# Second layer norm's gamma and beta moved from GpSimd to fused VectorE instructions, with the semaphores around `yg`, `y` and `rs` rearranged

A Trainium2 kernel in raw Bass, reviewed for correctness before it was run.

## The reference

~~~python
import numpy as np
import jax
import jax.numpy as jnp
def _softmax(x, axis=-1):
    return jax.nn.softmax(x, axis=axis)
def _gelu(x):
    return jax.nn.gelu(x, approximate=True)
def _silu(x):
    return jax.nn.silu(x)
def _sigmoid(x):
    return jax.nn.sigmoid(x)
def _layernorm(x, axis=-1, eps=1e-05):
    m = jnp.mean(x, axis=axis, keepdims=True)
    v = jnp.var(x, axis=axis, keepdims=True)
    return (x - m) / jnp.sqrt(v + eps)
def _scatter_add(tgt, idx, src, axis=0):
    return tgt.at[idx].add(src)
def _segment_sum(src, seg, n):
    return jax.ops.segment_sum(src, seg, n)
kernel_name = 'mk_cond_seq_d2_seqx_r4_c9cc2d'
def setup_inputs(seed: int=0):
    np.random.seed(seed)
    _w = jnp.asarray
    def _rec_inputs():
        import jax
        import jax.numpy as jnp
        _rk = jax.random.key(seed)
        x = -0.0002928 + 1 * jax.random.normal(jax.random.fold_in(_rk, 1), (128, 64, 256), jnp.float32)
        _lenS = 64 - jax.random.randint(jax.random.fold_in(_rk, 7), (128,), 0, max(1, 64 // 4) + 1, jnp.int32)
        _lenS2 = 64 - jax.random.randint(jax.random.fold_in(_rk, 8), (128,), 0, max(1, 64 // 4) + 1, jnp.int32)
        itok_B_0_7 = jax.random.randint(jax.random.fold_in(_rk, 11), (128,), 0, 8, jnp.int32)
        itok_B_0_15 = jax.random.randint(jax.random.fold_in(_rk, 12), (128,), 0, 16, jnp.int32)
        return (x, itok_B_0_7, itok_B_0_15)
    x, itok_B_0_7, itok_B_0_15 = _rec_inputs()
    def _L0_cond_setup():
        import jax, jax.numpy as jnp
        import numpy as np
        E, H, I = (8, 256, 1024)
        B, S = (4, 256)
        LN_EPS = 1e-12
        key = jax.random.key(seed)
        ks = jax.random.split(key, 8)
        x = jax.random.normal(ks[0], (B, S, H), dtype=jnp.float32)
        expert_idx = jax.random.randint(ks[1], (B,), 0, E, dtype=jnp.int64)
        Wi = jax.random.normal(ks[2], (E, H, I), dtype=jnp.float32) * 0.02
        bi = jnp.zeros((E, I), dtype=jnp.float32)
        Wo = jax.random.normal(ks[3], (E, I, H), dtype=jnp.float32) * 0.02
        bo = jnp.zeros((E, H), dtype=jnp.float32)
        gamma = jnp.ones((E, H), dtype=jnp.float32)
        beta = jnp.zeros((E, H), dtype=jnp.float32)
        return {'input_tensor': x, 'expert_idx': expert_idx, 'Wi': Wi, 'bi': bi, 'Wo': Wo, 'bo': bo, 'gamma': gamma, 'beta': beta}
    _L0_cond_all = _L0_cond_setup()
    _L0_cond_in = {k: v for k, v in _L0_cond_all.items() if k in ('Wi', 'bi', 'Wo', 'bo', 'gamma', 'beta')}
    del _L0_cond_all
    def _L1_cond_setup():
        import jax, jax.numpy as jnp
        import numpy as np
        B, S, D = (32, 256, 256)
        A = 64
        E = 16
        LN_EPS = 1e-05
        key = jax.random.key(seed)
        ks = jax.random.split(key, 10)
        s = lambda fan_in: 1.0 / np.sqrt(fan_in)
        return {'hidden_states': jax.random.normal(ks[0], (B, S, D), dtype=jnp.float32), 'domain_id': jax.random.randint(ks[1], (B,), 0, E, dtype=jnp.int64), 'down_W': jax.random.uniform(ks[2], (A, D), jnp.float32, -s(D), s(D)), 'down_b': jax.random.uniform(ks[3], (A,), jnp.float32, -s(D), s(D)), 'up_W': jax.random.uniform(ks[4], (D, A), jnp.float32, -s(A), s(A)), 'up_b': jax.random.uniform(ks[5], (D,), jnp.float32, -s(A), s(A)), 'expert_W': jax.random.uniform(ks[6], (E, A, A), jnp.float32, -s(A), s(A)), 'expert_b': jax.random.uniform(ks[7], (E, A), jnp.float32, -s(A), s(A)), 'domain_emb': jax.random.normal(ks[8], (E, A), dtype=jnp.float32), 'ln_gamma': jnp.ones((D,), jnp.float32), 'ln_beta': jnp.zeros((D,), jnp.float32)}
    _L1_cond_all = _L1_cond_setup()
    _L1_cond_in = {k: v for k, v in _L1_cond_all.items() if k in ('down_W', 'down_b', 'up_W', 'up_b', 'expert_W', 'expert_b', 'domain_emb', 'ln_gamma', 'ln_beta')}
    del _L1_cond_all
    return {'x': x, 'itok_B_0_7': itok_B_0_7, 'itok_B_0_15': itok_B_0_15, 'L0_cond_Wi': _L0_cond_in['Wi'], 'L0_cond_bi': _L0_cond_in['bi'], 'L0_cond_Wo': _L0_cond_in['Wo'], 'L0_cond_bo': _L0_cond_in['bo'], 'L0_cond_gamma': _L0_cond_in['gamma'], 'L0_cond_beta': _L0_cond_in['beta'], 'L1_cond_down_W': _L1_cond_in['down_W'], 'L1_cond_down_b': _L1_cond_in['down_b'], 'L1_cond_up_W': _L1_cond_in['up_W'], 'L1_cond_up_b': _L1_cond_in['up_b'], 'L1_cond_expert_W': _L1_cond_in['expert_W'], 'L1_cond_expert_b': _L1_cond_in['expert_b'], 'L1_cond_domain_emb': _L1_cond_in['domain_emb'], 'L1_cond_ln_gamma': _L1_cond_in['ln_gamma'], 'L1_cond_ln_beta': _L1_cond_in['ln_beta']}
def reference(x, itok_B_0_7, itok_B_0_15, L0_cond_Wi, L0_cond_bi, L0_cond_Wo, L0_cond_bo, L0_cond_gamma, L0_cond_beta, L1_cond_down_W, L1_cond_down_b, L1_cond_up_W, L1_cond_up_b, L1_cond_expert_W, L1_cond_expert_b, L1_cond_domain_emb, L1_cond_ln_gamma, L1_cond_ln_beta):
    import jax
    import jax.numpy as jnp
    def _L0_cond_ref(input_tensor, expert_idx, Wi, bi, Wo, bo, gamma, beta):
        import jax, jax.numpy as jnp
        import numpy as np
        E, H, I = (8, 256, 1024)
        B, S = (4, 256)
        LN_EPS = 1e-12
        Wi_b = Wi[expert_idx]
        bi_b = bi[expert_idx]
        Wo_b = Wo[expert_idx]
        bo_b = bo[expert_idx]
        g_b = gamma[expert_idx]
        be_b = beta[expert_idx]
        h = jax.nn.gelu(jnp.einsum('bsh,bhi->bsi', input_tensor, Wi_b) + bi_b[:, None, :], approximate=False)
        o = jnp.einsum('bsi,bih->bsh', h, Wo_b) + bo_b[:, None, :]
        r = o + input_tensor
        mu = jnp.mean(r, axis=-1, keepdims=True)
        var = jnp.mean(jnp.square(r - mu), axis=-1, keepdims=True)
        y = (r - mu) * jax.lax.rsqrt(var + LN_EPS)
        return y * g_b[:, None, :] + be_b[:, None, :]
    def _L1_cond_ref(hidden_states, domain_id, down_W, down_b, up_W, up_b, expert_W, expert_b, domain_emb, ln_gamma, ln_beta):
        import jax, jax.numpy as jnp
        import numpy as np
        B, S, D = (32, 256, 256)
        A = 64
        E = 16
        LN_EPS = 1e-05
        residual = hidden_states
        hidden = jnp.einsum('bsd,ad->bsa', hidden_states, down_W) + down_b
        hidden = jax.nn.gelu(hidden, approximate=False)
        valid = (domain_id >= 0) & (domain_id < E)
        idx = jnp.clip(domain_id, 0, E - 1)
        Wsel = expert_W[idx]
        bsel = expert_b[idx]
        expert_out = jnp.einsum('bsa,boa->bso', hidden, Wsel) + bsel[:, None, :]
        domain_output = jnp.where(valid[:, None, None], expert_out, hidden)
        hidden = domain_output + domain_emb[idx][:, None, :]
        hidden = jnp.einsum('bsa,da->bsd', hidden, up_W) + up_b
        x = hidden + residual
        mu = jnp.mean(x, axis=-1, keepdims=True)
        var = jnp.mean(jnp.square(x - mu), axis=-1, keepdims=True)
        return (x - mu) * jax.lax.rsqrt(var + LN_EPS) * ln_gamma + ln_beta
    x = _L0_cond_ref(x, itok_B_0_7, L0_cond_Wi, L0_cond_bi, L0_cond_Wo, L0_cond_bo, L0_cond_gamma, L0_cond_beta)
    x = _L1_cond_ref(x, itok_B_0_15, L1_cond_down_W, L1_cond_down_b, L1_cond_up_W, L1_cond_up_b, L1_cond_expert_W, L1_cond_expert_b, L1_cond_domain_emb, L1_cond_ln_gamma, L1_cond_ln_beta)
    return x
_drawn_inputs = setup_inputs
def setup_inputs(seed=0):
    import zlib
    import numpy as np
    out = dict(_drawn_inputs(seed))
    spreads = {'L0_cond_bi': (0.0, 0.1),
     'L0_cond_bo': (0.0, 0.1),
     'L0_cond_gamma': (1.0, 0.2),
     'L0_cond_beta': (0.0, 0.1),
     'L1_cond_ln_gamma': (1.0, 0.2),
     'L1_cond_ln_beta': (0.0, 0.1)}
    factors = {'L1_cond_down_b': 8.0}
    for name, (base, spread) in spreads.items():
        noise = np.random.default_rng([zlib.crc32(name.encode()), seed]).standard_normal(out[name].shape)
        drawn = base * np.exp(spread * noise) if base else spread * noise
        out[name] = jnp.asarray(drawn.astype(out[name].dtype))
    for name, factor in factors.items():
        out[name] = (out[name] * factor).astype(out[name].dtype)
    return out
~~~

## The kernel before

This version passed the check below.

Parts that the change does not touch are left out, as marked.

~~~python
import concourse.bass as bass
from concourse import mybir
from contextlib import ExitStack
B, S, D = 128, 64, 256
E0, I = 8, 1024
E1, A = 16, 64
P = 128
KD, KI = D // P, I // P
TILES = B // 2 + E0 // 2
SLOTS = 2 * TILES
ENTRIES = E1 + 2
WCH, NCH = 512, 8
CHUNKS = E0 * NCH
QC = WCH // 2
FIRST_CHUNKS = NCH
SLOTS_W = 4
XS, HS, WS = 8.0, 8.0, 512.0
AS, CS = 8.0, 512.0
EPS0, EPS1 = 1e-12, 1e-5
LEAD = NCH
STEPS = TILES + 5
GROUP, PARTS = 32, 3
IDX_SP = 0
IDX_PE = IDX_SP + 6 * STEPS
IDX_EXP = IDX_PE + 4 * STEPS + 3
IDX_CHUNK = IDX_EXP + TILES + 2
IDX_LEN = IDX_CHUNK + E0
def build(nc, t):
    fp32, f16, i32 = mybir.dt.float32, mybir.dt.float16, mybir.dt.int32
    ALU, ACT, AX = mybir.AluOpType, mybir.ActivationFunctionType, mybir.AxisListType
    ctx = ExitStack()
    with ctx:
        def sb(name, shape, dt=fp32):
            return ctx.enter_context(nc.sbuf_tensor(name, shape, dt))
        def pb(name, shape):
            return ctx.enter_context(nc.psum_tensor(name, shape, fp32))
        def sem(name):
            return ctx.enter_context(nc.semaphore(name))
        W = [sb(f"W{c}", [P, E0, 2, 2, QC], f16) for c in range(NCH)]
        w_flat = [w[:, :, :, :, :].rearrange("p e u r q -> p (e u r q)") for w in W]
        PLACE = 2 * WCH
# ... lines 42 to 45 left out
        lng = sb("lng", [P, D])
        lnb = sb("lnb", [P, D])
        upT = sb("upT", [P, D])
        downT = sb("downT", [P, KD, 2, A])
# ... lines 50 to 65 left out
        st1 = sb("st1", [P, 9])
        mv = sb("mv", [P, 2, 2])
        rs = sb("rs", [P, 2])
        z1 = sb("z1", [P, D])
        gb_tile = sb("gb_tile", [P, 2 * KD])
        yT = sb("yT", [P, KD, P])
        sel_tile = sb("sel_tile", [P, 4, P], f16)
        yg = sb("yg", [P, 2, D])
        a1 = sb("a1", [P, P])
        a1s = sb("a1s", [P, 2, P], f16)
# ... lines 76 to 83 left out
        def early(c, *shape):
            n = shape[0] if len(shape) == 1 else shape[0] * shape[1]
            a = home(c, E0 - 1)[:, taken[c]:taken[c] + n]
            taken[c] += n
            return a if len(shape) == 1 else a.rearrange("p (a b) -> p a b", b=shape[1])
        ew = [early(0, E1 // 2, A), early(1, E1 // 2, A)]
        wt = [early(2, 8, A), yg[:, :, :].rearrange("p a (b c) -> p (a b) c", c=A)]
        embb = early(3, 4, GROUP)
        oh_all = early(3, 4, GROUP)
# ... lines 93 to 140 left out
        g_in = sem("g_in")
        ln_in = sem("ln_in")
        first_in = [sem(f"first_in{n}") for n in range(FIRST_CHUNKS)]
        w_in = [sem(f"w_in{n}") for n in range(SLOTS_W)]
# ... lines 145 to 147 left out
        CHUNK_READY, FIRST_READY, SRC_READY, TILE_READY, ALL_READY = 1, 2, 3, 4, 5
# ... lines 149 to 168 left out
        b_ready = sem("b_ready")
        bo_ready = sem("bo_ready")
        parts_ready = sem("parts_ready")
        sel_ready = sem("sel_ready")
        c_round = sem("c_round")
        c_copied = sem("c_copied")
        c_hi = sem("c_hi")
        c_plain_hi = sem("c_plain_hi")
        c_plain = sem("c_plain")
        w_first_hi = sem("w_first_hi")
        w_first = sem("w_first")
        w_hi = sem("w_hi")
        w_lo = sem("w_lo")
        xhi_done = sem("xhi_done")
        x_split = sem("x_split")
        bi_done = sem("bi_done")
        s1_half = sem("s1_half")
        gelu_half = sem("gelu_half")
        hhi_half = sem("hhi_half")
        hlo_half = sem("hlo_half")
        s2_done = sem("s2_done")
        r1_done = sem("r1_done")
        st1_done = sem("st1_done")
        mv1_done = sem("mv1_done")
        rs_done = sem("rs_done")
        z1_done = sem("z1_done")
        tr_done = sem("tr_done")
        gb_done = sem("gb_done")
        yT_done = sem("yT_done")
        yg_done = sem("yg_done")
        down_done = sem("down_done")
        a1_done = sem("a1_done")
        a1_hi = sem("a1_hi")
        a1_lo = sem("a1_lo")
        sel_done = sem("sel_done")
        up_done = sem("up_done")
        r2_done = sem("r2_done")
        st2_done = sem("st2_done")
        mv2_done = sem("mv2_done")
        z2_done = sem("z2_done")
        zg_done = sem("zg_done")
        y_done = sem("y_done")
        block = ctx.enter_context(nc.Block())
        def need(eng, s, value):
            if isinstance(value, int) and value <= 0:
                return
            eng.wait_ge(s, value)
        def index(eng, at, top):
            return nc.values_load(idx[0:1, bass.ds(at, 1)], engines=[eng.engine], min_val=0, max_val=top,
                                  skip_runtime_bounds_check_because="the sorting clips every index")
        def indices(eng, at, count, top):
            return nc.values_load_multi_w_load_instructions(
                idx[0:1, bass.ds(at, count)], engines=[eng.engine], min_val=0, max_val=top,
                skip_runtime_bounds_check_because="the sorting clips every index")[1]
        HALF = [slice(0, A), slice(A, 2 * A)]
        def own(parts_n):
            return a1_own[P - parts_n:P, :].rearrange("p (b s) -> p b s", s=S)[:, 0:4:3, :]
        def exists(i):
            return not isinstance(i, int) or 0 <= i < TILES
        def run(eng, step, unroll=4, ahead=0):
            lead, mid = LEAD - ahead, CHUNKS - FIRST_CHUNKS - ahead
            for i in range(lead):
                j = i + ahead
                step(i, i % 2, i % 4, (j % NCH, (j + FIRST_CHUNKS) // NCH, j % SLOTS_W))
            tail = mid + (TILES - 2 - mid) // 4 * 4
            for begin, end, weights, times in ((lead, mid, True, unroll), (mid, tail, False, 4)):
                with eng.Fori(0, (end - begin) // times) as n:
                    i = eng.snap(n * times + begin)
                    for q in range(times):
                        step(i + q, q % 2, (begin + q) % 4,
                             (q, n + (FIRST_CHUNKS + LEAD) // NCH, (LEAD + q) % SLOTS_W) if weights else False)
            for i in range(tail, STEPS):
                step(i, i % 2, i % 4, False)
        def loads(i, parity, each):
            n = 16 * each
            return ((i - parity) // 2 + 1) * n if isinstance(i, int) else (i - parity) * (n // 2) + n
        def w_loads(i, slot_n):
            if isinstance(i, int):
                return 16 * ((i - slot_n) // SLOTS_W + 1)
            return (i - slot_n) * (16 // SLOTS_W) + 16
        FIRST_ORDER = (0, 2, 1, 3, 4, 5, 6, 7)
        @block.sync
        def _(sp):
            AHEAD = 2
# ... lines 253 to 267 left out
            def load_turned(b, i, parity):
                need(sp, x_split, i - 1)
                for n in range(2):
                    sp.dma_start(x_T[:, parity, :, S * n:S * n + S],
                                 t["xT"][bass.ds(b[n] * P, P), :].rearrange("p (k s) -> p k s", k=KD))\
                      .then_inc(xT_in[parity], 16)
            def load_natural(b, i, parity):
                need(sp, r1_done, i - 1)
                for n in range(2):
                    sp.dma_start(x_nat[S * n:S * n + S, parity, :], t["x"][bass.ds(b[n] * S, S), :])\
                      .then_inc(xnat_in[parity], 16)
            def load_later(j, expert, m, slot_n):
                if not isinstance(j, int) or j >= SLOTS_W:
                    sp.wait_ge(w_lo, j - (SLOTS_W - 1))
                sp.dma_start(stage[:, slot_n, :], t["w"][bass.ds((expert + m) * P, P), :]).then_inc(w_in[slot_n], 16)
# ... lines 283 to 293 left out
            sp.dma_start(g_t[:, :], t["gamma"].partition_broadcast(P)).then_inc(g_in, 16)
            for dst, name in ((lng, "ln_gamma"), (lnb, "ln_beta")):
                sp.dma_start(dst[:, :], t[name].partition_broadcast(P)).then_inc(ln_in, 16)
            sp.wait_ge(idx_ready, ALL_READY)
            def step(i, parity, four, weights):
# ... lines 299 to 306 left out
                if exists(i - 5):
                    sp.wait_ge(y_done, i - 4)
                    for n in range(2):
                        sp.dma_start(t["out"][bass.ds(b[4 + n] * S, S), :], y[S * n:S * n + S, 1 - parity, :])\
# ... lines 311 to 314 left out
            for n in range(2):
                sp.wait_ge(y_out[n], 16 * TILES)
        @block.gpsimd
        def _(pool):
# ... lines 319 to 338 left out
                ins.then_inc(pool_step, 1)
                pool.wait_ge(pool_step, n_pool[0])
            link(pool.memset(sel9[0:E0 + 1, :, :], 0.0))
            link(pool.affine_select(out=sel9[0:E0 + 1, 0:PARTS, :], in_=sel9[0:E0 + 1, 0:PARTS, :],
                                    compare_op=ALU.not_equal, fill=1.0, base=ENTRIES,
                                    pattern=[[0, PARTS], [-1, GROUP]], channel_multiplier=1))
            link(pool.affine_select(out=sel9[0:E0 + 1, 0:PARTS, 0:ENTRIES], in_=sel9[0:E0 + 1, 0:PARTS, 0:ENTRIES],
                                    compare_op=ALU.is_ge, fill=1.0, base=E0 - 1,
                                    pattern=[[0, PARTS], [0, ENTRIES]], channel_multiplier=-1))
            link(pool.memset(embb[HALF[0], :, :], 0.0))
            link(pool.memset(parts[:, :], 0.0))
            link(pool.memset(bo_parts[:, :], 0.0))
            pool.wait_ge(emb_in, 2 * 16)
            def thrice(a):
                return a.unsqueeze(1).to_broadcast([a.shape[0], PARTS, a.shape[1]])
            link(pool.tensor_tensor(embb[HALF[0], 0:PARTS, 0:E1], thrice(exb[HALF[0], :]), thrice(emb[HALF[0], :]),
                                    ALU.add))
            link(pool.tensor_copy(embb[HALF[0], 0:PARTS, E1:E1 + 1], thrice(emb[HALF[0], 0:1])))
            pool.tensor_copy(embb[HALF[0], 0:PARTS, E1 + 1:E1 + 2], thrice(emb[HALF[0], E1 - 1:E1]))\
                .then_inc(embb_ready, 1)
            def split_rows(whole, left, half, dst):
                for n in range(PARTS):
                    high = half[:, n * D:n * D + D]
                    link(pool.tensor_copy(high, whole if n == 0 else left))
                    at = slice(GROUP * n, GROUP * n + GROUP)
                    link(pool.tensor_copy(dst[at, :], high[at, :]))
                    if n < PARTS - 1:
                        link(pool.tensor_tensor(left, whole if n == 0 else left, high, ALU.subtract))
            pool.wait_ge(b_ready, 1)
            split_rows(b_s[:, :], b_rest, b_16, bo_parts)
            pool.sem_inc(bo_ready, 1)
            pool.wait_ge(idx_ready, TILE_READY)
            pool.wait_ge(cols_in, 2 * 16)
            def gather_bi(e, i, parity):
                need(pool, gelu_half, 2 * i - 2)
                pool.tensor_copy(bi_tile[:, parity, :], bi_c[:, bass.ds(e * KI, KI)]).then_inc(bi_done, 1)
            gather_bi(index(pool, IDX_EXP, E0 - 1), 0, 0)
            def step(i, parity, four, weights):
                e_third, e_before, _, _, e_next = indices(pool, i + (IDX_EXP - 3), 5, E0 - 1)
                if exists(i - 5):
                    last = y[:, 1 - parity, :]
                    pool.wait_ge(z2_done, i - 4)
                    if isinstance(i, int) and i == 5:
                        pool.wait_ge(ln_in, 2 * 16)
                    pool.tensor_tensor(last, last, lng[:, :], ALU.mult).then_inc(zg_done, 1)
                    pool.wait_ge(zg_done, i - 4)
                    pool.tensor_tensor(last, last, lnb[:, :], ALU.add).then_inc(y_done, 1)
                if exists(i - 3):
                    if isinstance(i, int) and i == 3:
                        pool.wait_ge(g_in, 16)
                    pool.wait_ge(z1_done, i - 2)
                    pool.tensor_tensor(yg[:, 1 - parity, :], z1[:, :], g_t[:, bass.ds(e_third * D, D)], ALU.mult)\
                        .then_inc(yg_done, 1)
                both = slice(0 if exists(i - 2) else 1, 2 if exists(i - 4) else 1)
                if exists(i - 2) or exists(i - 4):
                    if exists(i - 2):
                        pool.wait_ge(mv1_done, i - 1)
                    if exists(i - 4):
                        pool.wait_ge(mv2_done, i - 3)
                    pool.tensor_tensor(rs[:, both], mv[:, both, 1], neg_half[:, both], ALU.pow).then_inc(rs_done, 1)
                if exists(i - 2):
                    need(pool, yT_done, i - 2)
                    pool.tensor_copy(gb_tile[:, :], gb_c[:, bass.ds(e_before * 2 * KD, 2 * KD)]).then_inc(gb_done, 1)
                if exists(i):
                    if isinstance(i, int) and i == 0:
                        pool.wait_ge(sel_ready, 1)
                    need(pool, up_done, i - 3)
                    pool.tensor_copy(sel_tile[:, four, :].rearrange("p (n s) -> p n s", n=2),
                                     sel[:, bass.ds(2 * i, 2)].unsqueeze(2).to_broadcast([P, 2, S]))\
                        .then_inc(sel_done, 1)
                if exists(i + 1):
                    gather_bi(e_next, i + 1, 1 - parity)
                if isinstance(i, int) and i == 1:
                    pool.wait_ge(u_ready, 1)
                    pool.wait_ge(w_first, 1)
                    split_rows(u_s[:, :], rest[:, :], part_16, parts)
                    pool.sem_inc(parts_ready, 1)
            run(pool, step)
        @block.scalar
        def _(act):
            def high(out, place_n, staged):
                return nc.scalar.activation(W[out][:, bass.ds(place_n, 1), :, 0, :],
                                            staged.rearrange("p (a u q) -> p a u q", a=1, u=2), ACT.Copy, scale=WS)
            act.dma_start(exb[HALF[0], :], t["expert_b"]).then_inc(emb_in, 16)
            act.dma_start(emb[HALF[0], :], t["emb"]).then_inc(emb_in, 16)
            act.dma_start(bo_rows, t["bo"].rearrange("(e d) -> e d", d=D)).then_inc(bo_in, 16)
            act.dma_start(rows9[0:E0, :], t["beta"].rearrange("(e d) -> e d", d=D)).then_inc(rows_in, 16)
            act.dma_start(rows9[E0:E0 + 1, :], t["up_b"].rearrange("(a d) -> a d", a=1)).then_inc(rows_in, 16)
            act.dma_start(bi_c[:, :], t["bi"]).then_inc(cols_in, 16)
            act.dma_start(gb_c[:, :], t["gb"]).then_inc(cols_in, 16)
            act.wait_ge(const_ready, 6)
# ... lines 430 to 451 left out
            def high_x(i, parity):
                act.wait_ge(xT_in[parity], loads(i, parity, 2))
                need(act, s1_half, 2 * i - 2)
                nc.scalar.activation(x_hi[:, parity, :, :], x_T[:, parity, :, :], ACT.Copy, scale=XS)\
                    .then_inc(xhi_done, 1)
# ... lines 457 to 467 left out
            def gelu(i, parity, half):
                if half == 0:
                    act.wait_ge(bi_done, i + 1)
                act.wait_ge(s1_half, 2 * i + (half + 1))
                need(act, hlo_half, 2 * i + (half - 1))
                for c in range(half * KI // 2, (half + 1) * KI // 2):
                    ins = nc.scalar.activation(h[:, c, :], p_h[parity][:, c, :], ACT.Gelu,
# ... lines 475 to 481 left out
            def step(i, parity, four, weights):
# ... lines 483 to 487 left out
                if exists(i - 3):
                    act.wait_ge(down_done, i - 2)
                    need(act, a1_lo, i - 3)
                    if isinstance(i, int) and i == 3:
                        act.wait_ge(adapter_in, 6 * 16)
                    nc.scalar.activation(a1[:, :], p_d[:, 0:P], ACT.Gelu, bias=downb[:, :]).then_inc(a1_done, 1)
                    act.wait_ge(a1_done, i - 2)
                    need(act, up_done, i - 3)
                    nc.scalar.activation(own(P), a1[:, :].rearrange("p (n s) -> p n s", n=2), ACT.Copy, scale=AS)\
                        .then_inc(a1_hi, 1)
                if exists(i):
                    gelu(i, parity, 0)
                    high_h(i, parity, 0)
                    gelu(i, parity, 1)
                if isinstance(i, int) and i < 2:
                    copy_round(2 + i, [p_t[:, :], p_d[:, :]])
                if exists(i - 2):
# ... lines 505 to 514 left out
        def _(dve):
# ... lines 516 to 532 left out
            link(v.tensor_copy(tok[:, 0:1], tok_i[:, 0:1]))
            link(v.tensor_scalar(tmp[:, 0:1], tok[:, 0:1], 0.0, float(E0), ALU.is_lt, ALU.mult))
            link(v.tensor_tensor(tmp[:, 1:2], tok[:, 0:1], tmp[:, 0:1], ALU.add))
            link(v.tensor_scalar(cols[:, 3:4], tmp[:, 1:2], 0.0, float(E0 - 1), ALU.max, ALU.min))
            v.tensor_scalar(onehot[:, :], iota_e, cols[:, 3:4], None, ALU.is_equal).then_inc(onehot_ready, 1)
            dve.wait_ge(tok_in[1], 16)
            link(v.tensor_copy(tok[:, 1:2], tok_i[:, 1:2]))
            link(v.tensor_scalar(tmp[:, 2:3], tok[:, 1:2], -1.0, float(E1), ALU.max, ALU.min))
            link(v.tensor_scalar(tmp[:, 0:1], tmp[:, 2:3], 0.0, float(E1 + 1), ALU.is_lt, ALU.mult))
            link(v.tensor_scalar(tmp[:, 1:2], tmp[:, 2:3], float(E1), None, ALU.is_ge))
            link(v.tensor_tensor(tmp[:, 3:4], tmp[:, 2:3], tmp[:, 0:1], ALU.add))
            link(v.tensor_tensor(tmp[:, 2:3], tmp[:, 3:4], tmp[:, 1:2], ALU.add))
            link(v.tensor_scalar(cols[:, 2:3], tmp[:, 2:3], 2.0 * D, None, ALU.mult))
            dve.wait_ge(counted, 1)
            link(v.tensor_scalar(count_i[:, :], p_u[:, 0:E0], 1.0, None, ALU.add))
            link(v.tensor_scalar(even_i[:, :], count_i[:, :], 2 * B - 2, None, ALU.bitwise_and))
            link(v.tensor_copy(two_pairs[:, :], even_i[:, :]))
            link(v.scalar_tensor_tensor(key[:, :], two_pairs[:, :], float(E0), iota_e, ALU.mult, ALU.subtract))
            link(v.tensor_tensor(ahead[:, :, :], rows(key[:, :], E0), wide(key[:, :]), ALU.is_gt))
            link(v.tensor_reduce(place[:, :], ahead[:, :, :], AX.X, ALU.add))
            link(v.tensor_tensor(cube[0:1, :, :], rows(place[0:1, :], E0), wide(iota_e[0:1, :]), ALU.is_equal))
            link(v.tensor_tensor(cube[0:1, :, :], cube[0:1, :, :], rows(iota_e[0:1, :], E0), ALU.mult))
            link(v.tensor_reduce(ord_f[:, :], cube[0:1, :, :], AX.X, ALU.add))
            v.tensor_scalar(idx[:, IDX_CHUNK:IDX_LEN], ord_f[:, :], float(NCH), None, ALU.mult).then_inc(idx_ready, 1)
            link(v.tensor_tensor(cube[:, :, :], ahead[:, :, :], rows(two_pairs[:, :], E0), ALU.mult))
            link(v.tensor_reduce(first[:, :], cube[:, :, :], AX.X, ALU.add))
            dve.wait_ge(counted, 2)
            link(v.tensor_tensor(where[:, :], first[:, :], p_o[:, 0:E0], ALU.add))
            link(v.tensor_tensor(where[:, :], where[:, :], onehot[:, :], ALU.mult))
            link(v.tensor_reduce(slot[:, :], where[:, :], AX.X, ALU.add))
            v.tensor_scalar(at_slot[:, :], iota_r[:, :], slot[:, :], None, ALU.is_equal).then_inc(slots_ready, 1)
            v.tensor_scalar(before[:, :], iota_r[:, :], slot[:, :], None, ALU.is_gt).then_inc(cols_ready, 1)
            link(v.scalar_tensor_tensor(placed[:, :], place[:, :], float(PLACE), onehot[:, :], ALU.mult, ALU.mult))
            v.tensor_reduce(cols[:, 4:5], placed[:, :], AX.X, ALU.add).then_inc(cols_ready, 1)
            dve.wait_ge(src_row, 1)
            sp_idx = idx[:, IDX_SP:IDX_PE].rearrange("a (t r) -> a t r", r=6)
            src = p_t[0:1, 0:SLOTS].rearrange("a (t n) -> a t n", n=2)
            v.tensor_copy(sp_idx[:, 0:TILES, 0:2], src).then_inc(idx_ready, 1)
            v.tensor_copy(sp_idx[:, 0:TILES - 2, 2:4], src[:, 2:TILES, :]).then_inc(idx_ready, 1)
            iota_d = rows(iota_g[:, 0:ENTRIES], PARTS)
            v.tensor_scalar(oh_all[:, 0:PARTS, 0:ENTRIES], iota_d, tmp[:, 2:3], AS * CS, ALU.is_equal,
                            ALU.mult)\
                .then_inc(cols_ready, 1)
            v.tensor_scalar(oh_all[:, 0:PARTS, ENTRIES:ENTRIES + E0], rows(onehot[:, :], PARTS), AS * CS, None,
                            ALU.mult).then_inc(cols_ready, 1)
            dve.wait_ge(tile_rows, 1)
            pe_idx = idx[:, IDX_PE:IDX_PE + 4 * STEPS].rearrange("a (t r) -> a t r", r=4)
            v.tensor_copy(pe_idx[:, 4:TILES + 4, 2:4], p_d[0:1, 0:SLOTS].rearrange("a (t n) -> a t n", n=2))\
                .then_inc(sort_step, 1)
            by_tile = p_d[0:1, SLOTS:3 * SLOTS].rearrange("a (r t n) -> a r t n", r=2, n=2)
            v.tensor_copy(idx[:, IDX_EXP:IDX_EXP + TILES], by_tile[:, 0, :, 0]).then_inc(sort_step, 1)
            for n in range(2):
                v.tensor_copy(pe_idx[:, n:TILES + n, 1 - n], by_tile[:, 1, :, 0]).then_inc(sort_step, 1)
            n_sort[0] += 4
            dve.wait_ge(sort_step, n_sort[0])
# ... lines 588 to 590 left out
            def low_x(i, parity):
                dve.wait_ge(xhi_done, i + 1)
                v.scalar_tensor_tensor(x_lo[:, parity, :, :], x_T[:, parity, :, :], XS, x_hi[:, parity, :, :],
                                       ALU.mult, ALU.subtract).then_inc(x_split, 1)
            def low(out, place_n, staged):
                return v.scalar_tensor_tensor(W[out][:, bass.ds(place_n, 1), :, 1, :],
                                              staged.rearrange("p (a u q) -> p a u q", a=1, u=2),
                                              WS, W[out][:, bass.ds(place_n, 1), :, 0, :], ALU.mult, ALU.subtract)
            def low_round(r, banks):
                for n in range(2):
                    dve.wait_ge(c_hi, 2 * r + n + 1)
                    e = slice(4 * r + n, 4 * r + n + 3, 2)
                    v.scalar_tensor_tensor(ctab[:, e, 1, :], banks[n].rearrange("p (a d) -> p a d", d=D), CS,
                                           ctab[:, e, 0, :], ALU.mult, ALU.subtract).then_inc(c_copied, 1)
            both = [ph_flat[1][:, 0:WCH], ph_flat[1][:, WCH:2 * WCH]]
            for n, m in enumerate(FIRST_ORDER):
# ... lines 607 to 613 left out
            v.scalar_tensor_tensor(ctab[:, E1:ENTRIES, 1, :], rows(upT[:, :], 2), CS, ctab[:, E1:ENTRIES, 0, :],
                                   ALU.mult, ALU.subtract).then_inc(c_plain, 1)
            low_round(1, both)
            dve.wait_ge(dst_rows, 1)
            link(v.tensor_tensor(row, iota_r[0:1, :], p_u[0:1, SLOTS:2 * SLOTS], ALU.subtract))
            link(v.tensor_scalar(empty, p_u[0:1, 0:SLOTS], -1.0, 1.0, ALU.mult, ALU.add))
            link(v.scalar_tensor_tensor(row, row, float(B), empty, ALU.add, ALU.mult))
            v.tensor_tensor(sp_idx[:, 5:TILES + 5, 4:6], row.rearrange("a (t n) -> a t n", n=2),
                            p_u[0:1, 2 * SLOTS:3 * SLOTS].rearrange("a (t n) -> a t n", n=2), ALU.add)\
                .then_inc(idx_ready, 1)
            def split_h(i, parity, half):
                cols_h = slice(half * KI // 2, (half + 1) * KI // 2)
                dve.wait_ge(hhi_half, 2 * i + (half + 1))
                v.scalar_tensor_tensor(h_lo[:, parity, cols_h, :], h[:, cols_h, :], HS, h_hi[:, parity, cols_h, :],
                                       ALU.mult, ALU.subtract).then_inc(hlo_half, 1)
            def step(i, parity, four, weights):
                if isinstance(i, int) and i == 0:
                    dve.wait_ge(bo_ready, 1)
                if exists(i - 2):
                    dve.wait_ge(s2_done, i - 1)
                    dve.wait_ge(xnat_in[parity], loads(i - 2, parity, 2))
                    v.scalar_tensor_tensor(r1[:, :], p_o[:, 0:D], 1.0 / (HS * WS), x_nat[:, parity, :],
                                           ALU.mult, ALU.add).then_inc(r1_done, 1)
                    dve.wait_ge(r1_done, i - 1)
                    v.bn_stats(st1[:, 0:6], r1[:, :]).then_inc(st1_done, 1)
                    dve.wait_ge(st1_done, i - 1)
                if exists(i - 4):
                    dve.wait_ge(up_done, i - 3)
                    dve.wait_ge(yg_done, i - 3)
                    v.scalar_tensor_tensor(yg[:, parity, :], p_u[:, 0:D], 1.0 / (AS * CS), yg[:, parity, :],
                                           ALU.mult, ALU.add).then_inc(r2_done, 1)
                    dve.wait_ge(r2_done, i - 3)
                    v.bn_stats(st2[:, 0:6], yg[:, parity, :]).then_inc(st2_done, 1)
                if exists(i - 2):
                    v.bn_aggr(mv[:, 0, :], st1[:, :]).then_inc(mv1_done, 1)
                if exists(i - 4):
                    dve.wait_ge(st2_done, i - 3)
                if exists(i - 3):
                    dve.wait_ge(a1_hi, i - 2)
                    v.scalar_tensor_tensor(own(S), a1[S:P, :].rearrange("p (n s) -> p n s", n=2), AS, own(S),
                                           ALU.mult, ALU.subtract).then_inc(a1_lo, 1)
                if exists(i - 4):
                    v.bn_aggr(mv[:, 1, :], st2[:, :]).then_inc(mv2_done, 1)
                if exists(i - 1):
                    split_h(i - 1, 1 - parity, 1)
                if exists(i - 2):
                    dve.wait_ge(rs_done, i - 1)
                    need(dve, tr_done, i - 2)
                    need(dve, yg_done, i - 2)
                    v.tensor_scalar(z1[:, :], r1[:, :], mv[:, 0, 0:1], rs[:, 0:1], ALU.subtract, ALU.mult)\
                        .then_inc(z1_done, 1)
                if exists(i - 4):
                    dve.wait_ge(rs_done, i - 1)
                    if not isinstance(i, int) or i >= 6:
                        dve.wait_ge(y_out[parity], loads(i - 6, parity, 2))
                    v.tensor_scalar(y[:, parity, :], yg[:, parity, :], mv[:, 1, 0:1], rs[:, 1:2],
                                    ALU.subtract, ALU.mult).then_inc(z2_done, 1)
                if exists(i + 1):
                    low_x(i + 1, 1 - parity)
                if weights:
                    dve.wait_ge(w_hi, i + 1)
                    low(weights[0], weights[1], stage[:, weights[2], :]).then_inc(w_lo, 1)
                if exists(i):
                    split_h(i, parity, 0)
                if isinstance(i, int) and i < 2:
                    low_round(2 + i, [p_t[:, :], p_d[:, :]])
            run(dve, step, NCH)
        @block.tensor
        def _(pe):
            mm = nc.tensor.matmul
            UP_AT, DOWN_AT, TR_AT = 0, 2, 4
            PLACE_TOP, DOMAIN_TOP = (E0 - 1) * PLACE, (ENTRIES - 1) * 2 * D
            pe.wait_ge(onehot_ready, 1)
            pe.wait_ge(iota_ready, 7)
            mm(p_u[:, 0:E0], ones[:, :], onehot[:, :], start=True, stop=True).then_inc(counted, 1)
            mm(p_o[:, 0:E0], below[:, :], onehot[:, :], start=True, stop=True).then_inc(counted, 1)
            pe.wait_ge(expert_in, 2 * 16)
            pe.wait_ge(ident_ready, 1)
            for j in range(E1 // 2):
                two = ew[j // 4][HALF[0], 2 * (j % 4):2 * (j % 4) + 2, :].rearrange("p e o -> p (e o)")
                ins = nc.tensor.transpose(ph_flat[1][:, j * A:j * A + A], two, ident[HALF[0], 0:A])
            ins.then_inc(turned, 1)
            pe.wait_ge(pool_step, 3)
            pe.wait_ge(bo_in, 16)
            mm(ph_flat[0][:, 0:D], sel9[0:E0, :, :].rearrange("p a b -> p (a b)"), bo_rows, start=True, stop=True)\
                .then_inc(b_summed, 1)
            pe.wait_ge(slots_ready, 1)
            mm(p_t[0:1, 0:SLOTS], cols[:, 0:1], at_slot[:, :], start=True, stop=True).then_inc(src_row, 1)
            def c_tables(r, banks):
                for j in range(2 * r, 2 * r + 2):
                    for n in range(2):
                        both = wt[j // 4][HALF[n], 2 * (j % 4):2 * (j % 4) + 2, :].rearrange("p a b -> p (a b)")
                        ins = mm(banks[n][:, (j % 2) * D:(j % 2) * D + D], both, upT[HALF[n], :], start=True, stop=True)
                        if j == 2 * r + 1:
                            ins.then_inc(c_round, 1)
            pe.wait_ge(cols_ready, 4)
# ... lines 710 to 757 left out
            def step(i, parity, four, weights):
                def down():
                    pe.wait_ge(yT_done, i - 2)
                    if isinstance(i, int) and i == 3:
                        pe.wait_ge(adapter_in, 6 * 16)
                    for k in range(KD):
                        ins = mm(p_d[:, 0:P], downT[:, k, :, :], yT[:, k, :], start=(k == 0), stop=(k == KD - 1))
                    ins.then_inc(down_done, 1)
                def up():
                    if isinstance(i, int) and i == 4:
                        pe.wait_ge(parts_ready, 1)
                        pe.wait_ge(c_plain, 1)
                    need(pe, r2_done, i - 4)
                    pe.wait_ge(sel_done, i - 3)
                    mm(p_u[:, 0:D], sel_tile[:, four, :], parts[:, :], start=True, stop=False)
                    pe.wait_ge(a1_lo, i - 3)
                    for n in range(2):
                        for part in range(2):
                            ins = mm(p_u[:, 0:D], a1s[:, n, :], up_weights(n, part), start=False,
                                     stop=(n == 1 and part == 1))
                    ins.then_inc(up_done, 1)
                def transpose():
# ... lines 780 to 788 left out
                if exists(i):
                    first_addresses(here, range(2))
                    pe.wait_ge(x_split, i + 1)
                    if isinstance(i, int) and i == 1:
                        pe.wait_ge(c_copied, 4)
                for c in range(KI):
                    if exists(i):
                        if isinstance(i, int) and i == 0 and c in (0, 4):
                            pe.wait_ge(w_first, c // 2 + 2)
                        if c in (1, 3, 5):
# ... lines 799 to 802 left out
                    if exists(i - 1):
                        if c in (2, 4):
                            second_addresses(there, range(2 * c - 4, 2 * c))
                    if c == UP_AT and exists(i - 4):
                        for n in range(2):
                            for part in range(2):
                                pe.lower_ap(up_weights(n, part))
                        up()
                    if c == DOWN_AT and exists(i - 3):
                        down()
                if isinstance(i, int) and i == 0:
                    pe.wait_ge(u_ready, 1)
                    pe.wait_ge(idx_ready, TILE_READY)
                    c_tables(2, [p_t[:, :], p_d[:, :]])
                if isinstance(i, int) and i == 1:
                    pe.wait_ge(c_copied, 6)
                    c_tables(3, [p_t[:, :], p_d[:, :]])
                if isinstance(i, int) and i == 2:
                    pe.wait_ge(c_copied, 8)
                if exists(i - 1):
                    if isinstance(i, int) and i == 1:
                        pe.wait_ge(w_first, FIRST_CHUNKS)
                    elif weights:
                        pe.wait_ge(w_lo, i - 1)
                    else:
                        pe.wait_ge(w_lo, CHUNKS - FIRST_CHUNKS)
                    pe.wait_ge(hlo_half, 2 * i - 1)
                    need(pe, r1_done, i - 1)
                    pe.wait_ge(sel_done, i)
                    if isinstance(i, int) and i == 1:
                        pe.wait_ge(bo_ready, 1)
                    mm(p_o[:, 0:D], sel_tile[:, (four + 3) % 4, :], bo_parts[:, :], start=True, stop=False)
                for j in range(KI):
                    if j == TR_AT and exists(i - 2):
                        transpose()
                    if exists(i - 1):
                        if j == KI // 2:
                            pe.wait_ge(hlo_half, 2 * i)
                        ins = second_product(1 - parity, there, j)
                        if j == KI - 1:
# ... lines 843 to 845 left out
def kernel(x, itok_B_0_7, itok_B_0_15, L0_cond_Wi, L0_cond_bi, L0_cond_Wo, L0_cond_bo, L0_cond_gamma,
# ... lines 847 to 879 left out
    for name, a in arrays.items():
        a = np.ascontiguousarray(a)
        fed[f"in_{name}"] = a
        t[name] = nc.dram_tensor(f"in_{name}", a.shape, mybir.dt.from_np(a.dtype), kind="ExternalInput").ap()
    t["out"] = nc.dram_tensor("out", (SLOTS * S, D), mybir.dt.float32, kind="ExternalOutput").ap()
# ... lines 885 to 888 left out
~~~

## The change

The closing affine of the second layer norm took two GpSimd passes over `y` after VectorE had normalised it. The change folds it into two VectorE `scalar_tensor_tensor` instructions: `(yg - mean) * lng` in place as soon as `mv2_done` arrives, then `* rs + lnb` straight into `y`. GpSimd loses two full-width operations per tile and one hand-over before the store. Its remaining `yg` multiply is paced by `hlo_half` and guarded against reuse by `y_done`.

~~~diff
--- before.py
+++ after.py
@@ -204,10 +204,9 @@
         up_done = sem("up_done")
         r2_done = sem("r2_done")
         st2_done = sem("st2_done")
         mv2_done = sem("mv2_done")
-        z2_done = sem("z2_done")
-        zg_done = sem("zg_done")
+        t2_done = sem("t2_done")
         y_done = sem("y_done")
         block = ctx.enter_context(nc.Block())
         def need(eng, s, value):
             if isinstance(value, int) and value <= 0:
@@ -374,20 +373,14 @@
                 pool.tensor_copy(bi_tile[:, parity, :], bi_c[:, bass.ds(e * KI, KI)]).then_inc(bi_done, 1)
             gather_bi(index(pool, IDX_EXP, E0 - 1), 0, 0)
             def step(i, parity, four, weights):
                 e_third, e_before, _, _, e_next = indices(pool, i + (IDX_EXP - 3), 5, E0 - 1)
-                if exists(i - 5):
-                    last = y[:, 1 - parity, :]
-                    pool.wait_ge(z2_done, i - 4)
-                    if isinstance(i, int) and i == 5:
-                        pool.wait_ge(ln_in, 2 * 16)
-                    pool.tensor_tensor(last, last, lng[:, :], ALU.mult).then_inc(zg_done, 1)
-                    pool.wait_ge(zg_done, i - 4)
-                    pool.tensor_tensor(last, last, lnb[:, :], ALU.add).then_inc(y_done, 1)
                 if exists(i - 3):
                     if isinstance(i, int) and i == 3:
                         pool.wait_ge(g_in, 16)
                     pool.wait_ge(z1_done, i - 2)
+                    pool.wait_ge(hlo_half, 2 * min(i, TILES) - 1 if isinstance(i, int) else 2 * i - 1)
+                    need(pool, y_done, i - 4)
                     pool.tensor_tensor(yg[:, 1 - parity, :], z1[:, :], g_t[:, bass.ds(e_third * D, D)], ALU.mult)\
                         .then_inc(yg_done, 1)
                 both = slice(0 if exists(i - 2) else 1, 2 if exists(i - 4) else 1)
                 if exists(i - 2) or exists(i - 4):
@@ -653,8 +646,14 @@
                     v.scalar_tensor_tensor(own(S), a1[S:P, :].rearrange("p (n s) -> p n s", n=2), AS, own(S),
                                            ALU.mult, ALU.subtract).then_inc(a1_lo, 1)
                 if exists(i - 4):
                     v.bn_aggr(mv[:, 1, :], st2[:, :]).then_inc(mv2_done, 1)
+                if exists(i - 4):
+                    if isinstance(i, int) and i == 4:
+                        dve.wait_ge(ln_in, 2 * 16)
+                    dve.wait_ge(mv2_done, i - 3)
+                    v.scalar_tensor_tensor(yg[:, parity, :], yg[:, parity, :], mv[:, 1, 0:1], lng[:, :],
+                                           ALU.subtract, ALU.mult).then_inc(t2_done, 1)
                 if exists(i - 1):
                     split_h(i - 1, 1 - parity, 1)
                 if exists(i - 2):
                     dve.wait_ge(rs_done, i - 1)
@@ -662,13 +661,13 @@
                     need(dve, yg_done, i - 2)
                     v.tensor_scalar(z1[:, :], r1[:, :], mv[:, 0, 0:1], rs[:, 0:1], ALU.subtract, ALU.mult)\
                         .then_inc(z1_done, 1)
                 if exists(i - 4):
-                    dve.wait_ge(rs_done, i - 1)
+                    dve.wait_ge(t2_done, i - 3)
                     if not isinstance(i, int) or i >= 6:
                         dve.wait_ge(y_out[parity], loads(i - 6, parity, 2))
-                    v.tensor_scalar(y[:, parity, :], yg[:, parity, :], mv[:, 1, 0:1], rs[:, 1:2],
-                                    ALU.subtract, ALU.mult).then_inc(z2_done, 1)
+                    v.scalar_tensor_tensor(y[:, parity, :], yg[:, parity, :], rs[:, 1:2], lnb[:, :],
+                                           ALU.mult, ALU.add).then_inc(y_done, 1)
                 if exists(i + 1):
                     low_x(i + 1, 1 - parity)
                 if weights:
                     dve.wait_ge(w_hi, i + 1)
~~~

## The check

The check is the build for the chip, then a run in the instruction-level simulator with its race detector on. The run must end, and the outputs must be finite and agree with the reference within bounds. The ways it can end:

A. it passes
B. a data race: two accesses to the same memory (SBUF, PSUM or DRAM) that nothing orders, a PSUM bank conflict among them
C. a semaphore race: a wait that different increments can meet, or an increment or clear that is not ordered with a wait and can change what the wait sees
D. deadlock or hang: instructions wait on each other for ever, whether the build finds the cycle, the simulator stops, or the run times out
E. NaN or inf turns up in an output or on the way
F. wrong values: finite, but they differ from the reference by more than the check allows
G. a read of memory that was never written or still holds another tile's data, or an access out of bounds
H. the build refuses the kernel: no space, an operand or instruction that the hardware rules do not allow, or a check of the builder such as low-precision accumulation
I. the chip stops the program with an error

## The review, before the run

`TILES` = 64 + 4 = 68 and `STEPS` = 73. For VectorE and GpSimd, `run` unrolls steps 0–7, loops over 8–55 and 56–63, and unrolls 64–72 with integer `i`.

**`rs`, GpSimd to VectorE (least trust).** GpSimd writes `rs[:, both]` in every step where `exists(i - 2) or exists(i - 4)`, so i = 2..71. After step i, `rs_done` stands at i - 1.

VectorE reads `rs[:, 1:2]` in the new `y` instruction for i = 4..71. The old block began with `dve.wait_ge(rs_done, i - 1)`. The new one begins with `dve.wait_ge(t2_done, i - 3)`, which only VectorE itself increments. The remaining `rs_done` wait sits in the `z1` block under `exists(i - 2)`, which is true only for i = 2..69. For i = 4..69 that earlier wait covers the later read.

At i = 70 and 71, `exists(i - 2)` is false and `exists(i - 4)` is true.
- Step 70: GpSimd waits `mv2_done >= 67`, then writes `rs[:, 1:2]` and raises `rs_done` to 69.
- VectorE raises `mv2_done` to 67, runs `t2`, waits `t2_done >= 67` and the old `y_out[0]` store, then reads `rs[:, 1:2]`. Its last `rs_done` wait was for 68, in step 69.
- Nothing orders that read after the step-70 write. `yg_done >= 67` comes from GpSimd step 69. The store awaited through `y_out` is tile 64's, which is also earlier.
- Step 71 repeats this: `yg_done >= 68` is raised in GpSimd step 70 before that step's `rs` write, so it does not help.

The Trainium skill's architecture overview says engines run in parallel and synchronise only through semaphores, so this is an unordered cross-engine write and read. If the read wins, tile 66 or 67 is scaled with the preceding tile's `rs`.

**`mv[:, 1, :]`.** The same missing wait opens a second pair. VectorE's `bn_aggr(mv[:, 1, :], ...)` in step 71 can overwrite `mv[:, 1, 1]` while GpSimd's step-70 `pow` still reads it. Through step 69 the `z1` block's `rs_done` wait closes this.

**`yg` reuse: safe.** GpSimd step i writes `yg[:, 1 - parity]`, last read by VectorE's `y` in step i - 1. `y_done` is then i - 4, which is what `need(pool, y_done, i - 4)` asks.

**`t2` in place: safe.** `r2_done` and `st2_done` precede `bn_aggr`, and `mv2_done >= i - 3` precedes `t2`. `t2_done` precedes `y`.

**`y`: safe.** Within `step`, VectorE is now its only writer. `y_out[parity]` guards reuse, and the store's `y_done >= i - 4` matches VectorE step i - 1. Increments total 68.

**`hlo_half`: safe.** After VectorE step i - 1 it is 2i - 1. At i = 68 that is 135, and the `min(i, TILES)` cap keeps 135 for 69 and 70, below the total of 136.

**Deadlock: none found.** GpSimd step i waits only on VectorE step i - 1 for `z1_done`, `hlo_half` and `y_done`. The `hhi_half` and `s1_half` chain behind that needs GpSimd work from step i - 1 or earlier.

**`lng`, `lnb`: safe.** `dve.wait_ge(ln_in, 2 * 16)` at i = 4 precedes the first use, and the two loads give exactly 32.

**Semaphore use: safe.** `t2_done` and `y_done` each have one incrementing engine, in order. One semaphore fewer is allocated.

**Build: safe as far as shown.** The operand order follows existing `scalar_tensor_tensor` calls. The scalars are `[P, 1]` fp32, all operands lie in SBUF from partition 0, and in-place use already appears in `r2`.

**Numerics: safe.** `((r - mean) * lng) * rs + lnb` is the same algebra in fp32.

The race detector should report the `rs` read in the drain steps before any value comparison.

A 5%, B 88%, C 2%, D 1%, E 0.5%, F 2%, G 0.5%, H 0.5%, I 0.5%.
Forecast: B.

## The result

The version failed with a data race.

~~~text
RaceCondition: Single-core race (core 0)
READ(rs) without proper synchronization with prior op WRITE(rs) which is Pool instruction #384, but this READ is only synchronized with Pool instructions through #382.
Prior Instruction I-2825 :  PL TensorTensor wait:S[mv2_done]>=67 out=[dt.float32@rs_set+1:[[2, 128], [1, 1]]] in=[dt.float32@mv_set+3:[[4, 128], [2, 1]], dt.float32@neg_half_set+1:[[3, 128], [1, 1]]] op=AluOpType.pow  update:S[rs_done]++1
Current Instruction I-5028 : DVE TensorScalarPtr wait:S[y_out0]>=1056 out=[dt.float32@y_set:[[512, 128], [1, 256]]] in=[dt.float32@yg_set:[[512, 128], [1, 256]], dt.float32@rs_set+1:[[2, 128], [1, 1]], dt.float32@lnb_set:[[256, 128], [1, 256]]] op0=AluOpType.mult reverse0=False op1=AluOpType.add reverse1=False apply_transpose=False is_tensor_scalar_addr=False is_scalar_tensor_tensor=True is_tensor_tensor_scan=False negate_second_output=False  update:S[y_done]++1
~~~

## The repair

A later version passed the same check. Against the failing version:

~~~diff
--- before.py
+++ after.py
@@ -657,18 +657,19 @@
                     split_h(i - 1, 1 - parity, 1)
                 if exists(i - 2):
                     dve.wait_ge(rs_done, i - 1)
                     need(dve, tr_done, i - 2)
                     need(dve, yg_done, i - 2)
                     v.tensor_scalar(z1[:, :], r1[:, :], mv[:, 0, 0:1], rs[:, 0:1], ALU.subtract, ALU.mult)\
                         .then_inc(z1_done, 1)
                 if exists(i - 4):
                     dve.wait_ge(t2_done, i - 3)
+                    dve.wait_ge(rs_done, i - 1)
                     if not isinstance(i, int) or i >= 6:
                         dve.wait_ge(y_out[parity], loads(i - 6, parity, 2))
                     v.scalar_tensor_tensor(y[:, parity, :], yg[:, parity, :], rs[:, 1:2], lnb[:, :],
                                            ALU.mult, ALU.add).then_inc(y_done, 1)
                 if exists(i + 1):
                     low_x(i + 1, 1 - parity)
                 if weights:
                     dve.wait_ge(w_hi, i + 1)
                     low(weights[0], weights[1], stage[:, weights[2], :]).then_inc(w_lo, 1)
~~~

## Why

**The fault.** The change replaced `dve.wait_ge(rs_done, i - 1)` with `dve.wait_ge(t2_done, i - 3)` in front of the last VectorE instruction of the second layer norm. The new instruction still reads `rs[:, 1:2]`, which GpSimd writes. `t2_done` is incremented only by VectorE, so waiting on it says nothing about GpSimd beyond what VectorE's earlier waits already reach.

One other `rs_done` wait remains in VectorE's `step`, in the `z1` block under `if exists(i - 2)`. With `TILES` = 68 that block runs for i = 2 to 69. The `y` block runs under `if exists(i - 4)`, for i = 4 to 71. Up to i = 69 the `z1` wait stands earlier in the same step and asks for the same value, so it covers the later read. At i = 70 and 71 no `rs_done` wait is left.

**From the message to the trip.** The writer waits for `mv2_done` at 67. GpSimd's line is `pool.wait_ge(mv2_done, i - 3)`, so i = 70. The writer's output is only column 1 of `rs`, which agrees: at i = 70 `exists(i - 2)` is false and `both` becomes `slice(1, 2)`.

The reader waits for `y_out0` at 1056 = 33 × 32. `loads(i - 6, 0, 2)` gives ((i - 6) // 2 + 1) × 32, so again i = 70.

In that trip VectorE raises `mv2_done` to 67. GpSimd may then run its `pow`. VectorE meanwhile goes on to `t2` and the `y` instruction. Its newest `rs_done` wait was for 68, in step 69, and the step-70 write raises the count to 69. VectorE's other waits reach only earlier GpSimd work: `yg_done` at 67 is raised in GpSimd's step 69, and the `y_out` store belongs to tile 64. The detector therefore reports Pool instruction #384 as beyond what VectorE is synchronised with.

**The repair.** It adds `dve.wait_ge(rs_done, i - 1)` back inside the `y` block and keeps the `t2_done` wait. At i = 70 it asks for 69 and at i = 71 for 70, which are the counts after those trips' writes. GpSimd makes 70 such writes in all, for i = 2 to 71.

This is a cure: the count can be reached only after the very write whose value is read. It cannot close a circle with `mv2_done`, which VectorE raises earlier in the same step. Up to i = 69 the added wait repeats the one in the `z1` block and orders nothing new. The `t2_done` wait orders the in-place `yg` update before its read and had no part in the fault. Nothing else in the change was altered, and the run passed.

The restored wait also orders GpSimd's step-70 read of `mv[:, 1, 1]` before VectorE's step-71 `bn_aggr` overwrites it. The code of the failing version leaves that pair open, but the shown message does not report it.

**Not settled.** The message stops at the first race. Whether the outputs would have been wrong is not shown. Step 70 handles tile 66 and step 71 tile 67. The sorting lines round each expert's count up to even, so tile 66 holds real sequences only when at least six experts have odd counts, and tile 67 only when all eight have. Which case these inputs give is not shown.

## On a chip

It could do harm: the Trainium skill's architecture overview says engines run in parallel and synchronise only through semaphores, so if VectorE reads first, tile 66 or 67 is scaled with the `rs` of an earlier tile. By the sorting code this reaches real rows only when enough experts have odd counts. How the two engines' timing falls out on a chip was not run.

## The review in hindsight

The review was right in letter, buffer and trips. The deciding step was to write the range of each guard as numbers: the remaining `rs_done` wait holds "only for i = 2..69" while the read goes on to 71. From there it checked three of the waits VectorE still makes in the drain steps (`t2_done`, `yg_done`, `y_out`) and found that none of the three reaches the step-70 write. It did not go through `up_done` and `a1_hi`, which VectorE also waits on in step 70; the message's #382 shows that they do not reach that write either. The tool's 67 and 1056 fall on step 70.

It also named the open `mv` pair, which the message does not mention and which the repair closes.

One thing it left unweighed: it says a lost race scales "tile 66 or 67" wrongly, without counting that these tiles are padding unless at least six experts (for tile 67, all eight) have odd counts. That bears on the harm, not on the forecast.

## What to carry to other kernels

When a wait is taken away because another wait in the same step seems to cover it, write out the trips for which each guard is true. In a software pipeline the stages drain at different trips, so a wait borrowed from an earlier stage disappears before the later stage's last reads. For each operand of a rewritten instruction, name the engine that writes it and the wait that follows that write. A semaphore raised by the reading engine itself orders nothing from another engine unless that engine's own waits reach the write.
